# A change to a kernel

A Trainium2 kernel in raw Bass. Each change is traced through the code before it is run; then its result is given, and at the end why.

## The inputs

From the reference program:

~~~python
kernel_name = 'mk_sandwich_d1_jaxref_r4_36eee2'
~~~

The reference program's inputs, by name, type and shape:

~~~text
L0_attn_x: float32 [4, 1024, 512]
L0_attn_w_qkv: float32 [1536, 512]
L0_attn_b_qkv: float32 [1536]
L0_attn_w_out: float32 [512, 512]
L0_attn_b_out: float32 [512]
L0_ffn_gate_w: float32 [512, 1536]
L0_ffn_up_w: float32 [512, 1536]
L0_ffn_down_w: float32 [1536, 512]
L0_ffn_gate_scale: float32 [1536]
L0_ffn_up_scale: float32 [1536]
L0_ffn_down_scale: float32 [512]
~~~

## The kernel

This version passes the check below. Parts that the changes do not touch are left out, as marked.

~~~python
from contextlib import ExitStack
import numpy as np
import concourse.bass as bass
from concourse import mybir
F32 = mybir.dt.float32
F16 = mybir.dt.float16
U32 = mybir.dt.uint32
ALU = mybir.AluOpType
ACT = mybir.ActivationFunctionType
AX = mybir.AxisListType
P = 128
D = 512
KT = D // P
I = 1536
IT = I // P
H = 16
DH = D // H
HG = P // DH
TOK = 256
T = TOK // P
# ... lines 21 to 28 left out
def sandwich(nc, x, w_qkv_t, b_qk, b_v, w_out_t, b_out, gate_w, up_w, down_w, gate_s, up_s, down_s,
             mask_c, decay_q_c, decay_k_c, lam_c, eye_c, out):
    units = x.shape[0] // TOK
    per_seq = 1024 // TOK
    chunks = T * per_seq
    x_u = x.rearrange("(n t p) d -> n p t d", t=T, p=P)
    out_u = out.rearrange("(n t p) d -> n t p d", t=T, p=P)
    with ExitStack() as ctx:
        def sb(name, shape, dt=F32):
            return ctx.enter_context(nc.sbuf_tensor(name, shape, dt))
        def sem(name):
            return ctx.enter_context(nc.semaphore(name))
        dram_qk = nc.dram_tensor("dram_qk", [units, 2, 2, P, KT * TOK], F16, kind="Internal").ap()
        dram_kd = nc.dram_tensor("dram_kd", [units, 2, P, KT * TOK], F16, kind="Internal").ap()
        dram_v = nc.dram_tensor("dram_v", [units, T, P, 2 * D], F16, kind="Internal").ap()
        w_pool = sb("w_pool", [P, KT * 3 * D])
        w_halves = w_pool[:, :].bitcast(F16).rearrange("p (s k n) -> p s k n", s=2, k=KT)
        wqkv_hi, wqkv_lo = w_halves[:, 0], w_halves[:, 1]
        h_hl = w_pool[:, 0:3072].bitcast(F16).rearrange("p (s k t) -> p s k t", s=2, k=IT)
        sil = w_pool[:, 3072:3584].rearrange("p (j t) -> p j t", j=2)
        y2 = w_pool[:, 3584:4608].rearrange("p (t d) -> p t d", t=T)
        h32 = w_pool[:, 4608:5632].rearrange("p (i n) -> p i n", i=2)
        wout_hl = sb("wout_hl", [P, 2, KT, D], F16)
        gate_q = sb("gate_q", [P, KT, I], F16)
        up_q = sb("up_q", [P, KT, I], F16)
        down_q = sb("down_q", [P, IT, D], F16)
# ... lines 55 to 59 left out
        bv = sb("bv", [P, D])
        bo = sb("bo", [P, D])
        ds_t = sb("ds_t", [P, D])
        gs_t = sb("gs_t", [P, IT])
        us_t = sb("us_t", [P, IT])
# ... lines 65 to 67 left out
        eps_t = sb("eps_t", [P, 2, T])
        qk_hl = sb("qk_hl", [P, 2, 2 * KT, TOK], F16)
        q32 = sb("q32", [P, 2, 2, TOK])
        kd32 = sb("kd32", [P, KT, TOK])
        kd_hl = sb("kd_hl", [P, 2, KT, TOK], F16)
        v32 = sb("v32", [P, T, D])
        vv = sb("vv", [P, T, 2 * D], F16)
        att_pool = sb("att_pool", [P, KT * 3 * D])
        f_pool = sb("f_pool", [P, 8192])
        pr_hl = att_pool[:, 4096:KT * 3 * D].bitcast(F16).rearrange("p (s h c) -> p s h c", s=2, h=H)
# ... lines 78 to 80 left out
        kt_0 = sb("kt_0", [P, T, 2, D], F16)
        vva_0 = sb("vva_0", [P, T, 2 * D], F16)
# ... lines 83 to 87 left out
        qn_pool = sb("qn_pool", [P, 2 * KT * TOK])
# ... lines 89 to 96 left out
        x_first = f_magic[0][:, 0:KT * TOK].rearrange("p (k t) -> p k t", k=KT)
        p32 = sb("p32", [P, 2, D])
        o32 = sb("o32", [P, T, D])
        o_t = sb("o_t", [P, 2, KT, TOK], F16)
        o_scale = sb("o_scale", [P, 2, 5, T])
        xr = sb("xr", [P, 3, T, D])
        y32 = sb("y32", [P, T, D])
        hl_1 = sb("hl_1", [P, T, 2, D], F16)
        stats = sb("stats", [P, 4, T, 6])
        mv = sb("mv", [P, 4, T, 2])
        rstd = sb("rstd", [P, 4, 3, T])
        bank = [ctx.enter_context(nc.psum_tensor(f"bank{n}", [P, D], F32)) for n in range(6)]
        att = ctx.enter_context(nc.psum_tensor("att", [P, 2 * D], F32))
        b_gate, b_up = bank[0], bank[1]
        b_t = [bank[2][:, :], bank[3][:, :]]
        b_s = [bank[4], bank[5]]
        b_y = [att[:, 0:D], att[:, D:2 * D]]
# ... lines 114 to 138 left out
        v_spilled = [sem(f"v_spilled{t}") for t in range(T)]
        stored = [sem(f"stored{t}") for t in range(T)]
        qk_mm, v_mm, score_mm, carry_mm, state_mm, att_mm = (
            sem("qk_mm"), sem("v_mm"), sem("score_mm"), sem("carry_mm"), sem("state_mm"), sem("att_mm"))
        out_mm, gate_mm, up_mm, down_mm = sem("out_mm"), sem("gate_mm"), sem("up_mm"), sem("down_mm")
        x_hi_d, x_lo_d = sem("x_hi_d"), sem("x_lo_d")
        q_d, q_hi_d, q_lo_d = sem("q_d"), sem("q_hi_d"), sem("q_lo_d")
        k_hi_d, k_lo_d, kd_d, kd_hi_d, kd_lo_d = (
            sem("k_hi_d"), sem("k_lo_d"), sem("kd_d"), sem("kd_hi_d"), sem("kd_lo_d"))
        v_d, v_hi_d, v_lo_d = sem("v_d"), sem("v_hi_d"), sem("v_lo_d")
        p_d, p_hi_d, p_lo_d = sem("p_d"), sem("p_hi_d"), sem("p_lo_d")
        state_0, carry_d, state_dec, state_u, state_hi_d, state_lo_d = (
            sem("state_0"), sem("carry_d"), sem("state_dec"), sem("state_u"), sem("state_hi_d"), sem("state_lo_d"))
        o_half_d, o_d, o_max_d, o_exp_d, o_div_d, o_mul_d, o_hi_d, o_lo_d = (
# ... lines 153 to 158 stand in the diff
        mv_d = [sem(f"mv_d{n}") for n in range(4)]
        ve_d = [sem(f"ve_d{n}") for n in range(4)]
        pow_d = [sem(f"pow_d{n}") for n in range(4)]
        rs_d = [sem(f"rs_d{n}") for n in range(4)]
        nrm_d = [sem(f"nrm_d{n}") for n in range(4)]
        N_TAB, N_SCL = 3, 3
        LN_X, LN_Y, LN_X1, LN_Y2 = range(4)
        def at_least(engine, done, count):
            if count > 0:
                engine.wait_ge(done, count)
        def piece_in(n):
            w, k = (gate_w, up_w, down_w)[n // 4], n % 4
            if n < 8:
                return w[k * P:(k + 1) * P, :]
            return w[3 * k * P:3 * (k + 1) * P, :].rearrange("(c p) n -> p c n", p=P)
        def stage_for(n):
            return f_stage[n % 3] if n < 8 else f_stage[n % 3].rearrange("p (c n) -> p c n", n=D)
        def piece_out(n):
            if n < 8:
                return (gate_q, up_q)[n // 4][:, n % 4]
            return down_q[:, 3 * (n % 4):3 * (n % 4) + 3].rearrange("p c n -> p (c n)")
        UNIT_STEPS = {6: ((0, 0),), 7: ((0, 1),), 8: ((0, 2),), 9: ((0, 3),),
                      11: ((1, 0),), 12: ((1, 1), (1, 2)), 13: ((1, 3),)}
        def x_src(n):
            return xr[:, n % 2]
# ... lines 184 to 187 left out
        x_odd = xr[:, 2].rearrange("p t d -> p (t d)").bitcast(F16).rearrange("p (s k t) -> p s k t", s=2, k=KT)
# ... lines 189 to 193 left out
            return x_turned[n % 2], 32 * (n // 2 + 1)
        def qk_bank(n, i):
            if n < LEAD:
                return (b_t + b_y)[i]
            return (b_gate, b_up)[i % 2][:, :]
        def v_bank(n, t):
            return b_s[t][:, :] if n < LEAD else (b_gate, b_up)[t][:, :]
        def att_out(part):
            return att[:, :].rearrange("p (h s d) -> p h s d", s=2, d=DH)[:, :, part]
        def heads(g):
            return slice(HG * g, HG * (g + 1))
        def by_head(half):
            return half.rearrange("p (h c) -> p h c", h=HG)
        def over_d(table):
# ... lines 208 to 213 stand in the diff
            return slice(DH * j, DH * (j + 1))
        def has_carry(s, c):
            return (T * s + c) % chunks != 0
        def has_state(s, c):
            return (T * s + c) % chunks != chunks - 1
        def carries(s, c):
            n = T * s + c
            return n - (n + chunks - 1) // chunks
        def states(s, c):
            n = T * s + c
            return n - n // chunks
        block = ctx.enter_context(nc.Block())
        @block.sync
        def _(sp):
# ... lines 228 to 259 left out
            def spill_q(n):
                sp.wait_ge(q_lo_d, 2 * n + 2)
                for part in range(2):
                    sp.dma_start(dram_qk[n, 0, part], qk_hl[:, part, 0:KT].rearrange("p k t -> p (k t)")
                                 ).then_inc(q_spilled, 16)
            def spill_k(n):
                sp.wait_ge(k_lo_d, 2 * n + 2)
                for part in range(2):
                    sp.dma_start(dram_qk[n, 1, part], qk_hl[:, part, KT:2 * KT].rearrange("p k t -> p (k t)")
                                 ).then_inc(k_spilled, 16)
            def spill_kd(n):
                sp.wait_ge(kd_lo_d, 2 * n + 2)
                for part in range(2):
                    sp.dma_start(dram_kd[n, part], kd_hl[:, part].rearrange("p k t -> p (k t)")
# ... lines 274 to 293 left out
            def load_q(s):
                for part in range(2):
                    sp.dma_start(qn[:, s % 2, part].rearrange("p k t -> p (k t)"), dram_qk[s, 0, part]
# ... lines 297 to 317 left out
            def load_xr(s):
# ... lines 319 to 324 left out
                sp.dma_start(xr[:, s % 3], x_u[s]).then_inc(xr_in[s % 3], 16)
            def store(v, t):
                sp.wait_ge(fin_d, 2 * v + t + 1)
                sp.dma_start(out_u[v, t], y2[:, t]).then_inc(stored[t], 16)
# ... lines 329 to 347 left out
            for t, landed in enumerate((x_first_in, x_in[0])):
# ... lines 349 to 385 left out
            for s in range(2, units + 2):
                u, v = s - 1, s - 2
                if s == 2:
                    spill_v(units - 1)
                    spill_kd(units - 1)
                if v >= 1:
                    store(v - 1, 0)
                if s + 1 < units:
                    load_unit(s + 1)
                if v >= 1:
                    store(v - 1, 1)
                if s < units:
                    load_xr(s)
                if u < units:
                    turn_x1(u)
# ... lines 401 to 409 stand in the diff
                nc.scalar.activation(dst, src, ACT.Copy, scale=small[:, 11:12]).then_inc(w_hi_d, 1)
            def normalised(ln, dst, src, t):
                return nc.scalar.activation(dst, src, ACT.Identity, scale=rstd[:, ln, 0, t:t + 1],
                                            bias=rstd[:, ln, 1, t:t + 1])
            def x_normalise_tile(n, t):
                act.wait_ge(rs_d[LN_X], n + 2 if n else t + 1)
                normalised(LN_X, x_src(n)[:, t], x_src(n)[:, t], t).then_inc(nrm_d[LN_X], 1)
            def x_normalise(n):
                for t in range(T):
                    x_normalise_tile(n, t)
            def x_hi_tile(n, t):
                act.wait_ge(nrm_d[LN_X], 2 * n + t + 1)
                nc.scalar.copy(x_half(n)[:, t, 0], x_src(n)[:, t]).then_inc(x_hi_d, 1)
            def x_first_tile(t):
# ... lines 424 to 431 left out
            def q_hi(n, i):
# ... lines 433 to 436 left out
                for j in range(2):
                    o = 2 * i + j
                    ins = nc.scalar.activation(q32[:, i, j], qk_bank(n, i)[:, j * TOK:(j + 1) * TOK],
# ... lines 440 to 446 left out
            def k_hi(n, i):
                act.wait_ge(qk_mm, 4 * n + i + 1)
                at_least(act, k_spilled, 32 * n)
                for j in range(2):
                    o = 2 * i + j
                    ins = nc.scalar.activation(qk_hl[:, 0, o], qk_bank(n, i)[:, j * TOK:(j + 1) * TOK],
# ... lines 453 to 500 left out
            def y_normalise(u, t):
                act.wait_ge(rs_d[LN_Y], 2 * u + t + 1)
                normalised(LN_Y, y32[:, t], y32[:, t], t).then_inc(nrm_d[LN_Y], 1)
            def x1_hi(u, t):
                act.wait_ge(rs_d[LN_X1], 2 * u + t + 1)
                act.wait_ge(o_turned[t], 16 * (u + 1))
                normalised(LN_X1, y32[:, t], xr[:, u % 3, t], t).then_inc(nrm_d[LN_X1], 1)
                normalised(LN_X1, hl_1[:, t, 0], xr[:, u % 3, t], t).then_inc(x1_hi_d, 1)
            def y2_normalise(v, t):
                act.wait_ge(rs_d[LN_Y2], 2 * v + t + 1)
                normalised(LN_Y2, y2[:, t], y2[:, t], t).then_inc(nrm_d[LN_Y2], 1)
            def silu(v, i):
                act.wait_ge(gate_mm, 6 * v + i + 1)
                if i:
                    act.wait_ge(h_d, 6 * v + i)
                for j in range(2):
                    ins = nc.scalar.activation(sil[:, j], b_gate[:, j * TOK:(j + 1) * TOK], ACT.Silu,
                                               scale=gs_t[:, 2 * i + j:2 * i + j + 1])
                ins.then_inc(silu_d, 1)
            def h_hi(v, i):
                act.wait_ge(h_d, 6 * v + i + 1)
                nc.scalar.copy(h_hl[:, 0, 2 * i:2 * i + 2].rearrange("p k t -> p (k t)"),
# ... lines 523 to 526 left out
            nc.scalar.activation(small[:, 63:64], eps_t[:, 0, 0:1], ACT.Silu)
# ... lines 528 to 536 left out
            act.dma_start(ds_t[:, :], down_s).then_inc(scl_in, 16)
            act.wait_ge(w_scale_d, 1)
            for part in (1, 2, 0):
                for half in range(2):
                    w_hi(third(wqkv_hi, part, half), third(w_stage, part, half))
                if part == 1:
# ... lines 543 to 587 left out
                probs_hi(1, 0, 1)
                k_hi(n, 2)
                y_normalise(0, 1)
                k_hi(n, 3)
                x1_hi(0, 0)
                probs_hi(1, 1, 0)
                x1_hi(0, 1)
                probs_hi(1, 1, 1)
                state_hi(1, 1)
                kd_hi(n)
                v_hi(n)
                o_hi(1)
            def slot(s):
                n, u, v = s + LEAD, s - 1, s - 2
                attends, projects = s < units, u < units
# ... lines 603 to 608 stand in the diff
                if attends:
                    probs_hi(s, 0, 1)
                silu(v, 1)
                if v >= 1:
                    y2_normalise(v - 1, 1)
                h_hi(v, 1)
                if projects:
                    y_normalise(u, 0)
                silu(v, 2)
                if projects:
                    y_normalise(u, 1)
                h_hi(v, 2)
                silu(v, 3)
                if attends:
                    probs_hi(s, 1, 0)
                if projects:
                    x1_hi(u, 0)
                h_hi(v, 3)
                if attends:
                    probs_hi(s, 1, 1)
                silu(v, 4)
                if projects:
                    x1_hi(u, 1)
                h_hi(v, 4)
                silu(v, 5)
                if attends:
                    state_hi(s, 1)
# ... lines 636 to 647 stand in the diff
                pe.wait_ge(eps_d, 3)
                pe.wait_ge(row_sum_d, 1)
                nc.tensor.matmul(b_gate[:, 0:4], ones, row_sum[:, :], start=True, stop=True).then_inc(row_sum_mm, 1)
            def spread(out, col):
                return nc.tensor.matmul(out, small[:, col:col + 1].to_broadcast([P, P]), eye, start=True, stop=True)
            def spread_w_max():
                pe.wait_ge(w_max, 1)
                spread(b_gate[:, 0:P], 5).then_inc(w_max_all, 1)
            def spread_wout_max():
                pe.wait_ge(wout_max, 1)
                for n in range(3):
                    ins = spread(b_up[:, n * P:(n + 1) * P], 20 + n)
                ins.then_inc(wout_max_all, 1)
            def constant_products(count):
                for n in range(count):
                    nc.tensor.matmul(b_up[:, 0:2 * P], warm[:, 0:P], warm, start=True, stop=True)
            def turn_first(t):
                pe.wait_ge(nrm_d[LN_X], t + 1)
# ... lines 666 to 668 left out
            def project_first(o):
                for k in range(KT):
                    ins = nc.tensor.matmul(qk_bank(0, o // 2)[:, o % 2 * TOK:(o % 2 + 1) * TOK],
# ... lines 672 to 675 left out
            def project_qk(n, i):
# ... lines 677 to 689 left out
                for j in range(2):
                    o = 2 * i + j
                    for k in range(KT):
                        if n == 0 and i == 2 and j == 0 and k % 2 == 0:
                            pe.wait_ge(w_lo_d, k // 2 + 1)
                        for q, (a, b) in enumerate(((0, 0), (0, 1), (1, 0))):
                            ins = nc.tensor.matmul(qk_bank(n, i)[:, j * TOK:(j + 1) * TOK],
# ... lines 697 to 700 left out
            def project_v(n, t):
# ... lines 702 to 707 left out
                for k in range(KT):
                    for q, (a, b) in enumerate(((0, 0), (0, 1), (1, 0))):
                        ins = nc.tensor.matmul(v_bank(n, t), x_mov(n)[:, b, k, t * P:(t + 1) * P],
                                               (wqkv_hi, wqkv_lo)[a][:, k, 2 * D:3 * D],
# ... lines 712 to 725 left out
            def carry_and_state(s, c):
# ... lines 727 to 734 left out
                if has_carry(s, c):
                    pe.wait_ge(state_lo_d, states(s, c))
                    for g in range(KT):
                        for n, (a, b) in enumerate(((0, 0), (0, 1), (1, 0))):
# ... lines 739 to 742 left out
                if has_state(s, c):
                    v_halves = vva[s % 2][:, c].rearrange("p (h s d) -> p h s d", h=H, s=2)
                    k_cols = kt[s % 2][:, c].rearrange("t s (f g) -> t s g f", g=KT)
                    for g in range(KT):
                        for n, (a, b) in enumerate(((0, 0), (0, 1), (1, 0))):
# ... lines 748 to 767 left out
            def project(u, t):
# ... lines 769 to 773 left out
                for k in range(KT):
                    for n, (a, b) in enumerate(((0, 0), (0, 1), (1, 0))):
# ... lines 776 to 778 left out
            def gate_up(v, i):
                if i == 0:
                    pe.wait_ge(x1_turned, 32 * (v + 1))
                    if v:
                        pe.wait_ge(y2_d, 2 * v - 1)
# ... lines 784 to 787 left out
                for w, b, done in ((gate_q, b_gate, gate_mm), (up_q, b_up, up_mm)):
                    if done is up_mm:
                        if i:
                            pe.wait_ge(h_d, 6 * v + i)
                        else:
                            at_least(pe, y2_d, 2 * v)
                    for j in range(2):
                        o = 2 * i + j
                        for k in range(KT):
                            for part in range(2):
                                ins = nc.tensor.matmul(b[:, j * TOK:(j + 1) * TOK], w[:, k, o * P:(o + 1) * P],
                                                       x1_hl[:, v % 2, part, k], start=(k == 0 and part == 0),
                                                       stop=(k == KT - 1 and part == 1))
                    ins.then_inc(done, 1)
            def down(v, t, first, last):
                for k in range(first, last):
                    if t == 0 and k == 0:
                        pe.wait_ge(silu_d, 6 * v + 6)
                        pe.wait_ge(h_lo_d, 6 * v + 4)
                    elif t == 0 and k == IT - 4:
                        pe.wait_ge(h_lo_d, 6 * v + 5)
                    elif t == 0 and k == IT - 2:
                        pe.wait_ge(h_hi_d, 6 * v + 6)
                        pe.wait_ge(h_lo_d, 6 * v + 6)
                    elif t and k == 0:
                        pe.wait_ge(h_d, 6 * v + 6)
                    for part in range(2):
                        ins = nc.tensor.matmul((b_gate, b_up)[t][:, :], h_hl[:, part, k, t * P:(t + 1) * P],
                                               down_q[:, k], start=(k == 0 and part == 0),
# ... lines 817 to 822 stand in the diff
                if k:
                    project_qk(k, 0)
                    project_qk(k, 1)
                project_qk(k, 2)
                project_qk(k, 3)
                if k == 12:
                    sum_rows()
                project_v(k, 0)
                project_v(k, 1)
            def first_slot():
                scores(0, 0, 0)
                carry_and_state(0, 0)
                project_qk(LEAD, 0)
                scores(0, 0, 1)
                project_qk(LEAD, 1)
# ... lines 838 to 864 left out
            def slot(s):
# ... lines 866 to 877 left out
                gate_up(v, 2)
                if attends:
                    attend(s, 0)
                    scores(s, 1, 0)
                gate_up(v, 3)
                if attends:
                    scores(s, 1, 1)
                gate_up(v, 4)
                if attends:
                    carry_and_state(s, 1)
                gate_up(v, 5)
                if attends:
                    attend(s, 1)
                if projects:
                    for first, last in ((0, IT - 2), (IT - 2, IT)):
# ... lines 893 to 900 stand in the diff
            turn_first(0)
            constant_products(6)
            turn_first(1)
            constant_products(12)
            pe.wait_ge(x_first_d, 2)
            for k in range(KT):
                pe.wait_ge(w_in[k], 16)
            project_first(0)
            spread_w_max()
            project_first(1)
            project_first(2)
            project_first(3)
            for k in range(LEAD):
                ahead(k)
# ... lines 915 to 919 left out
        def _(pool):
            def inverse_std(ln, val, cols):
                nc.gpsimd.tensor_tensor(rstd[:, ln, 2, cols], mv[:, ln, cols, 1], eps_t[:, 0, cols],
                                        ALU.add).then_inc(ve_d[ln], 1)
                pool.wait_ge(ve_d[ln], val)
                nc.gpsimd.tensor_tensor(rstd[:, ln, 0, cols], rstd[:, ln, 2, cols], eps_t[:, 1, cols],
                                        ALU.pow).then_inc(pow_d[ln], 1)
                pool.wait_ge(pow_d[ln], val)
                for t in range(T)[cols]:
                    ins = nc.gpsimd.tensor_scalar(rstd[:, ln, 1, t:t + 1], mv[:, ln, t, 0:1], -1.0,
                                                  rstd[:, ln, 0, t:t + 1], ALU.mult, ALU.mult)
                ins.then_inc(rs_d[ln], 1)
            def inverse_std_x(n):
                pool.wait_ge(mv_d[LN_X], 2 * n + 2)
                at_least(pool, nrm_d[LN_X], 2 * n)
                inverse_std(LN_X, n + 2, slice(0, T))
            def inverse_std_first(t):
                pool.wait_ge(mv_d[LN_X], t + 1)
                inverse_std(LN_X, t + 1, slice(t, t + 1))
            def inverse_std_of(ln, u, t):
                pool.wait_ge(mv_d[ln], 2 * u + t + 1)
                at_least(pool, x1_hi_d if ln == LN_X1 else nrm_d[ln], 2 * (u - 1) + t + 1)
                inverse_std(ln, 2 * u + t + 1, slice(t, t + 1))
            def x_lo(n):
                for t in range(T):
                    pool.wait_ge(x_hi_d, 2 * n + t + 1)
                    nc.gpsimd.tensor_tensor(x_half(n)[:, t, 1], x_src(n)[:, t], x_half(n)[:, t, 0], ALU.subtract
                                            ).then_inc(x_lo_d, 1)
            def q_lo(n, i):
                pool.wait_ge(q_hi_d, 2 * n + i + 1)
                nc.gpsimd.tensor_tensor(qk_hl[:, 1, 2 * i:2 * i + 2].rearrange("p k t -> p (k t)"),
                                        q32[:, i].rearrange("p k t -> p (k t)"),
                                        qk_hl[:, 0, 2 * i:2 * i + 2].rearrange("p k t -> p (k t)"),
                                        ALU.subtract).then_inc(q_lo_d, 1)
            def kd_lo_half(n, i):
                pool.wait_ge(kd_hi_d, 2 * n + i + 1)
                nc.gpsimd.tensor_tensor(kd_hl[:, 1, 2 * i:2 * i + 2].rearrange("p k t -> p (k t)"),
                                        kd32[:, 2 * i:2 * i + 2].rearrange("p k t -> p (k t)"),
                                        kd_hl[:, 0, 2 * i:2 * i + 2].rearrange("p k t -> p (k t)"),
                                        ALU.subtract).then_inc(kd_lo_d, 1)
# ... lines 960 to 962 left out
            def v_lo(n):
                for t in range(T):
                    pool.wait_ge(v_hi_d, 2 * n + t + 1)
                    halves = vv[:, t].rearrange("p (h s d) -> p h s d", h=H, s=2)
                    nc.gpsimd.tensor_tensor(halves[:, :, 1], v32[:, t].rearrange("p (h d) -> p h d", h=H),
                                            halves[:, :, 0], ALU.subtract).then_inc(v_lo_d, 1)
            def state_decay(s, c):
# ... lines 970 to 972 left out
                if has_carry(s, c):
                    nc.gpsimd.tensor_tensor(state_d[:, :], state[:, :], over_e(lam[:, :]), ALU.mult
# ... lines 975 to 977 left out
            def probs_lo_block(s, c, g):
                pool.wait_ge(p_hi_d, 8 * s + 4 * c + g + 1)
                nc.gpsimd.tensor_tensor(pr_hl[:, 1, heads(g)], by_head(p32[:, g % 2]),
                                        pr_hl[:, 0, heads(g)], ALU.subtract).then_inc(p_lo_d, 1)
            def probs_lo(s, c, half):
                for g in range(2 * half, 2 * half + 2):
                    probs_lo_block(s, c, g)
            def residual(u, t):
                pool.wait_ge(nrm_d[LN_Y], 2 * u + t + 1)
                pool.wait_ge(xr_in[u % 3], 16 * (u // 3 + 1))
                nc.gpsimd.tensor_tensor(xr[:, u % 3, t], xr[:, u % 3, t], y32[:, t], ALU.add).then_inc(x1_d, 1)
            def x1_lo(u, t):
                pool.wait_ge(x1_hi_d, 2 * u + t + 1)
                nc.gpsimd.tensor_tensor(hl_1[:, t, 1], y32[:, t], hl_1[:, t, 0], ALU.subtract).then_inc(x1_lo_d, 1)
            def h_lo(v, i):
                pool.wait_ge(h_hi_d, 6 * v + i + 1)
# ... lines 994 to 999 stand in the diff
            nc.gpsimd.memset(eps_t[:, 0, :], EPS).then_inc(eps_d, 1)
            nc.gpsimd.memset(eps_t[:, 1, :], -0.5).then_inc(eps_d, 1)
            nc.gpsimd.memset(ones, 1.0).then_inc(eps_d, 1)
            nc.gpsimd.memset(state_hl[:, :], 0.0).then_inc(state_0, 1)
            pool.wait_ge(eps_d, 3)
            for t in range(T):
                inverse_std_first(t)
            x_lo(0)
            inverse_std_x(1)
            x_lo(1)
            def ahead(k):
                if k + 2 < units:
                    inverse_std_x(k + 2)
                if k:
# ... lines 1014 to 1019 left out
                if k == 12:
                    pool.wait_ge(norms_d, 2)
                    nc.gpsimd.tensor_tensor(small[:, 51:52], small[:, 50:51], eps_t[:, 1, 0:1], ALU.pow
# ... lines 1023 to 1040 left out
            def second_slot():
# ... lines 1042 to 1046 left out
                inverse_std_of(LN_Y, 0, 0)
                residual(0, 0)
                probs_lo_block(1, 0, 2)
                inverse_std_of(LN_Y, 0, 1)
                probs_lo_block(1, 0, 3)
                residual(0, 1)
                inverse_std_of(LN_X1, 0, 0)
                state_decay(1, 1)
                inverse_std_of(LN_X1, 0, 1)
# ... lines 1056 to 1059 left out
            def slot(s):
# ... lines 1061 to 1070 left out
                if v >= 1:
                    inverse_std_of(LN_Y2, v - 1, 1)
                if attends:
                    probs_lo(s, 0, 1)
                if v >= 1:
                    final(v - 1, 1)
                h_lo(v, 1)
                if projects:
                    inverse_std_of(LN_Y, u, 0)
                    inverse_std_of(LN_Y, u, 1)
# ... lines 1081 to 1083 left out
                if projects:
                    inverse_std_of(LN_X1, u, 0)
                if attends:
                    state_decay(s, 1)
                    probs_lo(s, 1, 0)
                if projects:
                    inverse_std_of(LN_X1, u, 1)
                    x1_lo(u, 0)
                h_lo(v, 3)
                if attends:
                    probs_lo(s, 1, 1)
                if projects:
                    x1_lo(u, 1)
                h_lo(v, 4)
                h_lo(v, 5)
                inverse_std_of(LN_Y2, v, 0)
                final(v, 0)
            first_slot()
# ... lines 1102 to 1109 stand in the diff
            def link(ins):
                links[0] += 1
                ins.then_inc(chain, 1)
                dve.wait_ge(chain, links[0])
            def col(a, n=1):
                return small[:, a:a + n]
            def power_of_two(dst, src, low, high):
                link(nc.vector.tensor_scalar(dst.bitcast(U32), src.bitcast(U32), EXPONENT, None, ALU.bitwise_and))
                link(nc.vector.tensor_scalar(dst, dst, low, high, ALU.max, ALU.min))
            def prepare_qkv():
                dve.wait_ge(bias_in, 16)
                link(nc.vector.tensor_reduce(col(7), bqk[:, :], AX.X, ALU.max, apply_absolute_value=True))
                nc.vector.tensor_scalar(col(4), col(7), 1.0 / 256.0, None, ALU.mult)
                for k in range(KT):
                    dve.wait_ge(w_in[k], 16)
# ... lines 1125 to 1130 left out
                link(nc.vector.tensor_reduce(col(6), b_gate[:, 0:P], AX.X, ALU.max))
                power_of_two(col(9), col(6), 2.0 ** -30, 2.0 ** 35)
                link(nc.vector.tensor_scalar(col(10), col(9), 2.0 ** -5, None, ALU.mult))
                nc.vector.reciprocal(col(11), col(10)).then_inc(w_scale_d, 1)
                dve.wait_ge(w_scale_d, 1)
                link(nc.vector.tensor_scalar(bqk[:, :], bqk[:, :], col(11), None, ALU.mult))
                for n, part in enumerate((1, 2, 0)):
                    for half in range(2):
                        w_lo(2 * n + half, third(wqkv_lo, part, half), third(wqkv_hi, part, half),
                             third(w_stage, part, half))
                dve.wait_ge(bv_in, 16)
                link(nc.vector.tensor_scalar(bv[:, :], bv[:, :], col(11), None, ALU.mult))
                link(nc.vector.tensor_tensor(col(12), col(10), col(10), ALU.mult))
                link(nc.vector.scalar_tensor_tensor(out=col(13), in0=col(12), scalar=2.0 ** P_SHIFT, in1=col(10),
                                                    op0=ALU.mult, op1=ALU.mult))
            def w_lo(n, lo, hi, src):
                dve.wait_ge(w_hi_d, n + 1)
                nc.vector.scalar_tensor_tensor(out=lo, in0=src, scalar=col(11), in1=hi, op0=ALU.mult,
                                               op1=ALU.subtract).then_inc(w_lo_d, 1)
            def magic(n):
# ... lines 1151 to 1157 left out
                nc.vector.tensor_scalar(buf, buf, E4M3_TINY, E4M3_MAGIC, ALU.max, ALU.mult).then_inc(f_magic_d, 1)
            def rounded_sum(n):
                dve.wait_ge(f_magic_d, n + 1)
                nc.vector.tensor_tensor(f_stage[n % 3], f_stage[n % 3], f_magic[n % 2], ALU.add).then_inc(f_sum_d, 1)
            def rounded(n):
                dve.wait_ge(f_sum_d, n + 1)
                nc.vector.tensor_tensor(piece_out(n), f_stage[n % 3], f_magic[n % 2], ALU.subtract
# ... lines 1165 to 1172 left out
            def scale_wout():
                dve.wait_ge(wout_max_all, 1)
                link(nc.vector.tensor_reduce(col(36, 3), b_up[:, 0:3 * P].rearrange("p (n q) -> p n q", n=3), AX.X,
                                             ALU.max))
                power_of_two(col(16), col(36), 2.0 ** -60, 2.0 ** 100)
                link(nc.vector.tensor_scalar(col(17), col(16), 2.0 ** -13, None, ALU.mult))
                nc.vector.tensor_tensor(col(13), col(13), col(17), ALU.mult)
                nc.vector.reciprocal(col(18), col(17)).then_inc(wout_scale_d, 1)
                dve.wait_ge(wout_scale_d, 1)
            def split_wout():
                dve.wait_ge(wout_hi_d, 1)
                nc.vector.scalar_tensor_tensor(out=wout_hl[:, 1], in0=wout_stage, scalar=col(18),
                                               in1=wout_hl[:, 0], op0=ALU.mult, op1=ALU.subtract
# ... lines 1186 to 1191 left out
            def row_sums():
                dve.wait_ge(row_max_d, 12)
                link(nc.vector.tensor_reduce(col(24), row_max[:, :], AX.X, ALU.max))
                link(nc.vector.tensor_scalar(col(25), col(24), E4M3_OVER, 0.0, ALU.mult, ALU.mult))
                link(nc.vector.tensor_tensor(row_max[:, 0:8], row_max[:, 0:8], row_max[:, 0:8], ALU.mult))
                link(nc.vector.tensor_reduce(row_sum[:, 0:2], row_max[:, 0:8].rearrange("p (w k) -> p w k", w=2), AX.X,
                                             ALU.add))
                nc.vector.tensor_scalar(row_sum[:, 2:4], row_sum[:, 0:2], 0.0, col(25), ALU.mult, ALU.add
                                        ).then_inc(row_sum_d, 1)
            def norms():
                dve.wait_ge(row_sum_mm, 1)
                nc.vector.tensor_scalar(col(26, 4), b_gate[:, 0:4], 1.0, None, ALU.mult).then_inc(norms_d, 1)
                dve.wait_ge(norms_d, 1)
                link(nc.vector.tensor_scalar(col(24), col(26), 2.0 ** -60, None, ALU.add))
                nc.vector.tensor_scalar(col(50), col(27), 2.0 ** -60, col(24), ALU.add, ALU.mult).then_inc(norms_d, 1)
            def scale_h():
                dve.wait_ge(root_d, 1)
                link(nc.vector.reciprocal(col(52), col(51)))
                link(nc.vector.tensor_tensor(col(53), col(37), col(38), ALU.mult))
                link(nc.vector.scalar_tensor_tensor(out=col(54), in0=col(52), scalar=float(D), in1=col(53),
                                                    op0=ALU.mult, op1=ALU.mult))
                power_of_two(col(55), col(54), 2.0 ** -60, 2.0 ** 100)
                link(nc.vector.tensor_scalar(col(56), col(55), 2.0 ** -14, None, ALU.mult))
                link(nc.vector.reciprocal(col(57), col(56)))
                nc.vector.tensor_scalar(us_t[:, :], us_t[:, :], col(57), None, ALU.mult)
                link(nc.vector.tensor_scalar(ds_t[:, :], ds_t[:, :], col(56), col(28), ALU.mult, ALU.add))
            def moments(ln, val, src, t):
                nc.vector.bn_stats(stats[:, ln, t], src).then_inc(bn_d[ln], 1)
                dve.wait_ge(bn_d[ln], val)
                if ln == LN_X:
                    at_least(dve, rs_d[ln], (val - 1) // 2 + 1 if val > T else 0)
                else:
                    at_least(dve, rs_d[ln], val - T)
                nc.vector.bn_aggr(mv[:, ln, t], stats[:, ln, t]).then_inc(mv_d[ln], 1)
# ... lines 1226 to 1229 left out
            def k_lo(n, i):
# ... lines 1231 to 1236 left out
                for j in range(2):
                    o = 2 * i + j
                    half = qk_bank(n, i)[:, j * TOK:(j + 1) * TOK]
                    ins = nc.vector.scalar_tensor_tensor(
                        out=kd32[:, o - KT].rearrange("p (t c) -> p t c", t=T),
                        in0=half.rearrange("p (t c) -> p t c", t=T), scalar=bqk[:, o:o + 1],
                        in1=decay_k[:, o - KT].unsqueeze(1).to_broadcast([P, T, P]), op0=ALU.add, op1=ALU.mult)
                ins.then_inc(kd_d, 1)
                for j in range(2):
                    o = 2 * i + j
                    ins = nc.vector.scalar_tensor_tensor(out=qk_hl[:, 1, o], in0=qk_bank(n, i)[:, j * TOK:(j + 1) * TOK],
                                                         scalar=bqk[:, o:o + 1], in1=qk_hl[:, 0, o],
                                                         op0=ALU.add, op1=ALU.subtract)
                ins.then_inc(k_lo_d, 1)
            def v_sum(n, t):
                dve.wait_ge(v_mm, 2 * n + t + 1)
                at_least(dve, v_lo_d, 2 * (n - 1) + t + 1)
                nc.vector.tensor_tensor(v32[:, t], v_bank(n, t), bv[:, :], ALU.add).then_inc(v_d, 1)
            def masked(s, c, half):
                for g in range(2 * half, 2 * half + 2):
                    dve.wait_ge(score_mm, 8 * s + 4 * c + g + 1)
                    at_least(dve, p_lo_d, 8 * s + 4 * c + g - 1)
                    nc.vector.tensor_tensor(by_head(p32[:, g % 2]), by_head(b_s[g % 2][:, :]),
                                            mask[:, heads(g)], ALU.mult).then_inc(p_d, 1)
            def o_heads(c):
                return o32[:, c].rearrange("p (h d) -> p h d", d=DH)
            def carry_and_state(s, c):
                if has_carry(s, c):
                    dve.wait_ge(carry_mm, carries(s, c) + 1)
                    at_least(dve, o_lo_d, 2 * s)
                    nc.vector.tensor_tensor(o_heads(c), b_t[0].rearrange("p (h d) -> p h d", d=DH),
                                            over_d(decay_q[:, :]), ALU.mult).then_inc(carry_d, 1)
                if has_state(s, c):
# ... lines 1270 to 1273 left out
                    for j in range(HG):
                        r = strip(j)
                        ins = nc.vector.tensor_tensor(
                            state[r], b_t[1][r, :].rearrange("p (g n) -> p g n", g=KT)[:, :, r],
                            state_d[r], ALU.add)
                    ins.then_inc(state_u, 1)
            def state_lo(s, c):
# ... lines 1281 to 1283 left out
                for j in range(HG):
                    r = strip(j)
                    ins = nc.vector.scalar_tensor_tensor(out=state_hl[r, 1, :, r], in0=state[r],
                                                         scalar=2.0 ** -STATE_SHIFT, in1=state_hl[r, 0, :, r],
                                                         op0=ALU.mult, op1=ALU.subtract)
                ins.then_inc(state_lo_d, 1)
            def out_sum(s, c):
                n = 2 * s + c + 1
                dve.wait_ge(att_mm, n)
                if has_carry(s, c):
                    dve.wait_ge(carry_d, carries(s, c) + 1)
                    ins = nc.vector.tensor_tensor(o_heads(c), att_out(0), o_heads(c), ALU.add)
                else:
                    at_least(dve, o_lo_d, 2 * s)
                    ins = nc.vector.tensor_scalar(o_heads(c), att_out(0), 1.0, None, ALU.mult)
                ins.then_inc(o_half_d, 1)
                dve.wait_ge(o_half_d, n)
                nc.vector.tensor_tensor(o_heads(c), att_out(1), o_heads(c), ALU.add).then_inc(o_d, 1)
# ... lines 1302 to 1305 left out
            def scale_o(s, tiles, val):
# ... lines 1307 to 1310 left out
                dve.wait_ge(o_exp_d, val)
                nc.vector.tensor_scalar(sc[:, 2], sc[:, 1], 2.0 ** -60, 2.0 ** -14, ALU.max, ALU.mult
                                        ).then_inc(o_div_d, 1)
                dve.wait_ge(o_div_d, val)
                nc.vector.tensor_scalar(sc[:, 4], sc[:, 2], col(13), None, ALU.mult)
                nc.vector.reciprocal(sc[:, 3], sc[:, 2]).then_inc(o_mul_d, 1)
            def o_lo_tile(s, c):
                dve.wait_ge(o_hi_d, 2 * s + c + 1)
                nc.vector.scalar_tensor_tensor(out=hl_1[:, c, 1], in0=o32[:, c],
                                               scalar=o_scale[:, s % 2, 3, c:c + 1], in1=hl_1[:, c, 0],
                                               op0=ALU.mult, op1=ALU.subtract).then_inc(o_lo_d, 1)
# ... lines 1322 to 1324 left out
            def y_moments(u, t):
                dve.wait_ge(out_mm, 2 * u + t + 1)
                at_least(dve, x1_lo_d, 2 * (u - 1) + t + 1)
                nc.vector.scalar_tensor_tensor(out=y32[:, t], in0=b_y[t], scalar=o_scale[:, u % 2, 4, t:t + 1],
                                               in1=bo[:, :], op0=ALU.mult, op1=ALU.add).then_inc(y_d, 1)
                dve.wait_ge(y_d, 2 * u + t + 1)
                moments(LN_Y, 2 * u + t + 1, y32[:, t], t)
            def x1_moments(u, t):
                dve.wait_ge(x1_d, 2 * u + t + 1)
                moments(LN_X1, 2 * u + t + 1, xr[:, u % 3, t], t)
            def product(v, i):
                dve.wait_ge(up_mm, 6 * v + i + 1)
                dve.wait_ge(silu_d, 6 * v + i + 1)
                if i >= 2:
                    dve.wait_ge(h_lo_d, 6 * v + i - 1)
                for j in range(2):
                    ins = nc.vector.scalar_tensor_tensor(out=h32[:, i % 2, j * TOK:(j + 1) * TOK],
                                                         in0=b_up[:, j * TOK:(j + 1) * TOK],
                                                         scalar=us_t[:, 2 * i + j:2 * i + j + 1], in1=sil[:, j],
                                                         op0=ALU.mult, op1=ALU.mult)
                ins.then_inc(h_d, 1)
            def y2_scale(v, t):
                dve.wait_ge(down_mm, 2 * v + t + 1)
# ... lines 1348 to 1353 stand in the diff
            for t, landed in enumerate((x_first_in, x_in[0])):
                dve.wait_ge(landed, 16)
                moments(LN_X, t + 1, x_src(0)[:, t], t)
            prepare_qkv()
            def ahead(k):
                if k + 2 < units:
                    moments_x(k + 2)
                if k < 12:
                    magic(k)
                    rounded_sum(k)
                if k == 1:
                    limits()
                if k == 3:
                    scale_wout()
                if k == 5:
# ... lines 1369 to 1387 left out
            def first_slot():
# ... lines 1389 to 1398 left out
                scale_o(0, slice(0, 1), 1)
# ... lines 1400 to 1405 left out
                scale_o(0, slice(1, T), T)
# ... lines 1407 to 1409 left out
            def second_slot():
# ... lines 1411 to 1430 left out
                scale_o(1, slice(0, T), 3)
                o_lo(1)
            def slot(s):
# ... lines 1434 to 1439 left out
                if v >= 1:
                    y2_moments(v - 1, 1)
# ... lines 1442 to 1461 left out
                if attends:
                    carry_and_state(s, 1)
                product(v, 5)
                if attends:
                    out_sum(s, 1)
                    o_max(s, 1)
                    scale_o(s, slice(0, T), s + 2)
                    state_lo(s, 1)
                    o_lo(s)
                y2_scale(v, 0)
                if v < units - 1:
                    y2_scale(v, 1)
                y2_moments(v, 0)
            first_slot()
# ... lines 1476 to 1483 stand in the diff
    lam = np.exp(-slopes).astype(np.float64)
    pos = np.arange(P, dtype=np.float64)
    diff = pos[None, :] - pos[:, None]
    mask = np.where(diff[:, None, :] >= 0, lam[None, :, None] ** np.maximum(diff, 0.0)[:, None, :], 0.0)
    shift = np.ceil(np.log2(49152.0 ** 2 / (1 - lam) / 65504.0))
    def rows(a):
        return a.reshape(H // HG, HG).repeat(DH, axis=1).T
    return {
        "mask_c": mask * 2.0 ** -P_SHIFT,
        "decay_q_c": lam[None, :] ** (pos[:, None] + 1) * 2.0 ** (shift[None, :] - P_SHIFT),
        "decay_k_c": rows(lam)[:, :, None] ** (P - 1 - pos) * rows(2.0 ** (STATE_SHIFT - shift))[:, :, None],
        "lam_c": rows(lam ** P),
        "eye_c": np.eye(P),
    }
def kernel(L0_attn_x, L0_attn_w_qkv, L0_attn_b_qkv, L0_attn_w_out, L0_attn_b_out, L0_ffn_gate_w, L0_ffn_up_w,
# ... lines 1499 to 1507 left out
    laid = {
        "x": x.reshape(-1, D),
        "w_qkv_t": np.asarray(L0_attn_w_qkv).T,
        "b_qk": columns(b_qkv),
        "b_v": rows(b_qkv[2 * D:]),
# ... lines 1513 to 1528 left out
    args["out"] = nc.dram_tensor("out_x", (x.shape[0] * x.shape[1], D), F32, kind="ExternalOutput").ap()
# ... lines 1530 to 1532 left out
~~~

## The check

Each version is built for the chip and then run in the instruction-level simulator with its race detector on. The run must end, and the outputs must be finite and agree with the reference within bounds. A version can fail by a data race, a semaphore race, a deadlock, NaN or inf, wrong values, a read of memory that it has not written, or a refusal by the build. The simulator fills memory that was never written with NaN and refuses most reads of bytes that still belong to an earlier tile.

## Change 1, to the kernel above

~~~diff
--- before.py
+++ after.py
@@ -153,6 +153,7 @@
             sem("o_half_d"), sem("o_d"), sem("o_max_d"), sem("o_exp_d"), sem("o_div_d"), sem("o_mul_d"),
             sem("o_hi_d"), sem("o_lo_d"))
         y_d, x1_d, x1_hi_d, x1_lo_d = sem("y_d"), sem("x1_d"), sem("x1_hi_d"), sem("x1_lo_d")
+        centred_d, last_d = sem("centred_d"), sem("last_d")
         silu_d, h_d, h_hi_d, h_lo_d, y2_d, fin_d = (
             sem("silu_d"), sem("h_d"), sem("h_hi_d"), sem("h_lo_d"), sem("y2_d"), sem("fin_d"))
         bn_d = [sem(f"bn_d{n}") for n in range(4)]
@@ -208,6 +209,9 @@
             return table.unsqueeze(2).to_broadcast([P, H, DH])
         def over_e(table):
             return table.unsqueeze(2).to_broadcast([P, KT, DH])
+        last_tile = out_u[units - 1, T - 1]
+        def cols(h):
+            return slice(h * D // 2, (h + 1) * D // 2)
         def third(w, part, half):
             return w[:, 2 * half:2 * half + 2, part * D:(part + 1) * D]
         def strip(j):
@@ -401,9 +405,10 @@
                 if s < units:
                     turn_o(s)
             store(units - 1, 0)
-            store(units - 1, 1)
-            for t in range(T):
-                sp.wait_ge(stored[t], 16 * units)
+            sp.wait_ge(last_d, 2)
+            sp.dma_start(last_tile[:, cols(1)], y2[:, 1, cols(1)]).then_inc(stored[1], 16)
+            sp.wait_ge(stored[0], 16 * units)
+            sp.wait_ge(stored[1], 16 * (units + 1))
         @block.scalar
         def _(act):
             def w_hi(dst, src):
@@ -603,6 +608,8 @@
                 if attends:
                     probs_hi(s, 0, 0)
                 silu(v, 0)
+                if v == units - 1:
+                    y2_normalise(v - 1, 0)
                 if attends:
                     state_hi(s, 0)
                 h_hi(v, 0)
@@ -636,12 +643,14 @@
                 h_hi(v, 5)
                 if attends:
                     o_hi(s)
-                y2_normalise(v, 0)
+                if v != units - 2:
+                    y2_normalise(v, 0)
             first_slot()
             second_slot()
             for s in range(2, units + 2):
                 slot(s)
-            y2_normalise(units - 1, 1)
+            act.wait_ge(last_d, 1)
+            act.dma_start(last_tile[:, cols(0)], y2[:, 1, cols(0)]).then_inc(stored[1], 16)
         @block.tensor
         def _(pe):
             def sum_rows():
@@ -817,6 +826,16 @@
                                                stop=(k == IT - 1 and part == 1))
                 if last == IT:
                     ins.then_inc(down_mm, 1)
+            def down_by_halves(v):
+                pe.wait_ge(h_d, 6 * v + 6)
+                for h, b in enumerate((b_up, b_gate)):
+                    if h:
+                        pe.wait_ge(y2_d, 2 * v + 1)
+                    for k in range(IT):
+                        for part in range(2):
+                            ins = nc.tensor.matmul(b[:, cols(h)], h_hl[:, part, k, P:TOK], down_q[:, k, cols(h)],
+                                                   start=(k == 0 and part == 0), stop=(k == IT - 1 and part == 1))
+                    ins.then_inc(down_mm, 1)
             def ahead(k):
                 if k == 3:
                     spread_wout_max()
@@ -893,8 +912,8 @@
                         for t in range(T):
                             down(v, t, first, last)
                 else:
-                    for t in range(T):
-                        down(v, t, 0, IT)
+                    down(v, 0, 0, IT)
+                    down_by_halves(v)
             pe.wait_ge(eps_d, 3)
             constant_products(40)
             pe.wait_ge(eye_in, 16)
@@ -994,6 +1013,12 @@
                 nc.gpsimd.tensor_tensor(h_hl[:, 1, 2 * i:2 * i + 2].rearrange("p k t -> p (k t)"), h32[:, i % 2],
                                         h_hl[:, 0, 2 * i:2 * i + 2].rearrange("p k t -> p (k t)"),
                                         ALU.subtract).then_inc(h_lo_d, 1)
+            def last_root(val):
+                nc.gpsimd.tensor_tensor(rstd[:, LN_Y2, 2, 1:2], mv[:, LN_Y2, 1:2, 1], eps_t[:, 0, 1:2],
+                                        ALU.add).then_inc(ve_d[LN_Y2], 1)
+                pool.wait_ge(ve_d[LN_Y2], val)
+                nc.gpsimd.tensor_tensor(rstd[:, LN_Y2, 0, 1:2], rstd[:, LN_Y2, 2, 1:2], eps_t[:, 1, 1:2],
+                                        ALU.pow).then_inc(pow_d[LN_Y2], 1)
             def final(v, t):
                 pool.wait_ge(nrm_d[LN_Y2], 2 * v + t + 1)
                 nc.gpsimd.tensor_tensor(y2[:, t], xr[:, v % 3, t], y2[:, t], ALU.add).then_inc(fin_d, 1)
@@ -1102,8 +1127,9 @@
             second_slot()
             for s in range(2, units + 2):
                 slot(s)
-            inverse_std_of(LN_Y2, units - 1, 1)
-            final(units - 1, 1)
+            pool.wait_ge(mv_d[LN_Y2], 2 * units)
+            pool.wait_ge(nrm_d[LN_Y2], 2 * units - 2)
+            last_root(2 * units)
         @block.vector
         def _(dve):
             links = [0]
@@ -1348,6 +1374,24 @@
                 at_least(dve, stored[t], 16 * v)
                 nc.vector.tensor_tensor(y2[:, t], (b_gate, b_up)[t][:, :], ds_t[:, :], ALU.mult
                                         ).then_inc(y2_d, 1)
+            def last_part(h):
+                dve.wait_ge(down_mm, 2 * units + h)
+                nc.vector.tensor_tensor(y2[:, 1, cols(h)], (b_up, b_gate)[h][:, cols(h)], ds_t[:, cols(h)], ALU.mult).then_inc(y2_d, 1)
+                dve.wait_ge(y2_d, 2 * units + h)
+                nc.vector.bn_stats(stats[:, LN_Y, h], y2[:, 1, cols(h)]).then_inc(bn_d[LN_Y2], 1)
+            def last_tile_out():
+                dve.wait_ge(bn_d[LN_Y2], 2 * units + 1)
+                dve.wait_ge(rs_d[LN_Y2], 2 * units - 2)
+                nc.vector.bn_aggr(mv[:, LN_Y2, 1], stats[:, LN_Y]).then_inc(mv_d[LN_Y2], 1)
+                dve.wait_ge(mv_d[LN_Y2], 2 * units)
+                nc.vector.tensor_scalar(y2[:, 1], y2[:, 1], mv[:, LN_Y2, 1, 0:1], None, ALU.subtract).then_inc(centred_d, 1)
+                dve.wait_ge(centred_d, 1)
+                dve.wait_ge(pow_d[LN_Y2], 2 * units)
+                for h in range(2):
+                    nc.vector.scalar_tensor_tensor(out=y2[:, 1, cols(h)], in0=y2[:, 1, cols(h)],
+                                                   scalar=rstd[:, LN_Y2, 0, 1:2],
+                                                   in1=xr[:, (units - 1) % 3, 1, cols(h)], op0=ALU.mult, op1=ALU.add
+                                                   ).then_inc(last_d, 1)
             def y2_moments(v, t):
                 dve.wait_ge(y2_d, 2 * v + t + 1)
                 moments(LN_Y2, 2 * v + t + 1, y2[:, t], t)
@@ -1476,8 +1520,11 @@
             second_slot()
             for s in range(2, units + 2):
                 slot(s)
-            y2_scale(units - 1, 1)
-            y2_moments(units - 1, 1)
+            dve.wait_ge(stored[1], 16 * (units - 1))
+            dve.wait_ge(mv_d[LN_Y], 2 * units)
+            for h in range(2):
+                last_part(h)
+            last_tile_out()
 def constants():
     first = 2.0 ** (-2.0 ** (-(np.log2(H) - 3)))
     slopes = np.array([first ** (i + 1) for i in range(H)], dtype=np.float32)
~~~

### Trace

1. Hunks in order.
 - Semaphores `centred_d` and `last_d` are added.
 - `last_tile` and `cols(h)` (0:256, 256:512) are added.
 - SP's tail replaces `store(units - 1, 1)` with a half-tile DMA, and raises the final wait on `stored[1]`.
 - ACT moves `y2_normalise(units-2, 0)` from the end of slot v=units-2 to after `silu(units-1, 0)`. Its tail becomes a DMA of cols(0).
 - PE gains `down_by_halves`, using `b_up`, `b_gate`, `down_mm` and `y2_d`.
 - Pool gains `last_root`, which replaces the last `inverse_std_of` and `final`.
 - DVE gains `last_part` and `last_tile_out`, which use `stats[:, LN_Y]`, `mv`, `y2[:, 1]` and `xr`.

2. Does the ACT move deadlock? Write U for units. Pool at the end of slot v=U-2 runs `inverse_std_of(LN_Y2, U-2, 0)`, then `final(U-2, 0)`, which waits for nrm_d at 2U-3. ACT supplies that only after `silu(U-1, 0)`, which waits for gate_mm 6(U-1)+1. PE's `gate_up(U-1, 0)` needs x1_turned 32U and y2_d 2U-3. The x1 halves for u=U-1 come from Pool's `x1_lo(u, 1)`, which stands before `final` in the same slot. SP's `turn_x1(U-1)` is in slot s=U, behind stores of unit U-3 only. The value y2_d 2U-3 is `y2_scale(U-2, 0)`, which waits for stored[0] at 16(U-2), the stores up to U-3. None of these needs Pool past its blocked `final`. Lines 784-787 and the bodies of the turns are left out. On the printed lines the chain is open-ended, so no cycle.

3. Is the order of nrm_d[LN_Y2] kept? ACT now emits (U-3,1), (U-2,0), (U-2,1), (U-1,0): the first in slot v=U-2, the next two in slot v=U-1 with `y2_normalise(v - 1, 1)` later, the last at the slot's end since v != U-2. The totals are 2U-4, 2U-3, 2U-2, 2U-1, the values that the `final` calls name. The deferred call reads rstd column 0. Pool rewrites it for U-1 only after nrm_d reaches 2(U-2)+1 = 2U-3, which is that call's own increment. y2[:, 0] is rewritten by `y2_scale(U-1, 0)` only after stored[0] reaches 16(U-1), which follows fin_d from `final(U-2, 0)`.

4. PE tail, v=U-1. `down(v, 0, 0, IT)` waits for silu_d 6v+6 and ends with h_lo_d 6v+6, so all of h_hl is written. It fills `b_gate` and brings down_mm to 2U-1. `down_by_halves` waits for h_d 6v+6, so `product(v, 5)` has finished with `b_up`. With h=0 it writes b_up[:, 0:256] and down_mm becomes 2U. With h=1 it waits for y2_d at 2v+1 = 2U-1. Before the tail y2_d is exactly 2(U-1)+1 after `y2_scale(U-1, 0)`, which is the reader of `b_gate`. It then writes b_gate[:, 256:512], and down_mm is 2U+1.

5. Operands: h_hl has 6144 fp16 per partition = 2·12·256, so P:TOK is the second token tile, 128 columns. `down_q[:, k, cols(h)]` is 256 wide, and the output is [128, 256] inside one bank. Each half has a first matmul with start. The PSUM page says this clears bits over the whole bank, but no other group is open there, and data already read is not needed.

6. Bank conflicts: while PE writes `b_up`, DVE may read `b_gate` in `y2_scale(U-1, 0)`. While PE writes `b_gate`, DVE may read `b_up` in `last_part(0)`. These are different banks. `last_part(h)` waits for down_mm 2U+h and picks `(b_up, b_gate)[h][:, cols(h)]`, the same bank and columns as the writer. One input is in PSUM and one in SBUF, output fp32 in SBUF: legal.

7. y2[:, 1] before `last_part`: the wait stored[1] ≥ 16(U-1) covers the stores of units 0 to U-2, U-1 of them. So the old contents are out. Can the two new DMAs on stored[1] meet that wait early? They follow last_d, which follows this DVE wait, so they cannot.

8. Borrowed stats: `stats[:, LN_Y, h]` was last read by bn_aggr of LN_Y. mv_d[LN_Y] ≥ 2U is every `y_moments`, two per unit. Each bn_stats reads the half just written, after y2_d ≥ 2U+h. The counts are y2_d 2U, 2U+1. bn_d[LN_Y2] stands at 2U-1 after `y2_moments(U-1, 0)`, then 2U, 2U+1. The wait for 2U+1 covers both. The bn_aggr takes [P, 2, 6], two chunks of six over equal counts of 256, contiguous per partition. Mean and variance over 512 are the same quantity as before. The Trainium skill does not say how bn_aggr takes several chunks; the innermost record stays six wide, and the passing calls already aggregate such records.

9. mv[:, LN_Y2, 1] is overwritten after rs_d ≥ 2U-2, the increment of `inverse_std_of(LN_Y2, U-2, 1)`, its last reader. mv_d goes from 2U-1 to 2U, and both DVE and Pool wait for 2U.

10. Pool `last_root(2U)`: ve_d and pow_d stand at 2U-1 after (U-1, 0), so the waits for 2U are exact. nrm_d ≥ 2U-2 means ACT has read rstd for (U-2, 1). The GPSIMD page warns about reading what a different core wrote; here ve_d is waited for between the add and the pow. All operands are [P, 1] fp32 in SBUF. The negated mean is not needed, since DVE subtracts the mean itself. Pool and DVE only read mv together.

11. DVE finish: the centring subtract follows bn_d (both reads of y2 complete), y2_d and mv_d. Then centred_d and pow_d 2U are waited for, so no same-engine read goes unwaited, the case for which the VectorE page demands a semaphore. The result is (y2 - mean)·rstd + xr, the same as Identity followed by `final`. xr[(U-1)%3, 1] is the residual: `x1_hi` and the moments only read it, and DVE waited for x1_d 2U in `x1_moments`. `load_xr` runs for s < units only, so nothing overwrites it.

12. Output: ACT sends cols(0) at last_d 1 while DVE writes cols(1), disjoint bytes. SP sends cols(1) at last_d 2. Could the shared stored[1] be a semaphore race? The DMA page warns that two in-flight DMAs on one semaphore make an intermediate count ambiguous. The only remaining wait is for 16(U-1)+32 = 16(U+1), the full total, so partial counts cannot satisfy it. `stored[0]` ends at 16U.

13. Does the tail cycle? `last_tile_out` waits for pow_d, behind Pool's `final(U-1, 0)`, behind ACT's normalise of tile 0, behind Pool's rs_d 2U-1, behind `y2_moments(U-1, 0)`, which DVE issues before the tail. That closes forward. SP's `store(U-1, 0)` needs only fin_d 2U-1. The parameter `cols` in `inverse_std` shadows the new helper locally and harmlessly.

14. Weighing: no fault found. The riskiest new access is the write of b_gate[:, 256:512] while tile 0's product may still be read there. `pe.wait_ge(y2_d, 2 * v + 1)` closes it. Remaining doubts are the shared stored[1] under the detector and the two-chunk bn_aggr; both look sound. The forecast is a pass.

Verdict before the run: it passes the check (chance of passing: 88 in 100).

### Result

The version passed the check. It also gave the right result on a Trainium2 chip.

## Why change 1 passed

A near version failed with a data race:

~~~text
PsumBankConflict: PSUM bank conflict (core 0): DVE READ(bank1) and the earlier PE WRITE(bank1) both use PSUM bank 1, partitions 0-31, and nothing orders them: the earlier instruction is PE instruction #8411 and engine DVE is only synchronized with PE instructions through #8391.
Prior Instruction I-12320 :  PE Matmult out=[dt.float32@bank1_set+256:[[512, 128], [1, 256]]] in=[dt.float16@down_q_set+4864:[[6144, 128], [1, 256]], dt.float16@w_pool_set+5504:[[12288, 128], [1, 128]]] start_tensor_calc=False stop_tensor_calc=False tile_size=(128, 128) tile_position=(0, 0) 
[cut]
~~~

From that version to this one:

~~~diff
--- before.py
+++ after.py
@@ -829,8 +829,10 @@
             def down_by_halves(v):
                 pe.wait_ge(h_d, 6 * v + 6)
-                for h in range(2):
+                for h, b in enumerate((b_up, b_gate)):
+                    if h:
+                        pe.wait_ge(y2_d, 2 * v + 1)
                     for k in range(IT):
                         for part in range(2):
-                            ins = nc.tensor.matmul(b_up[:, cols(h)], h_hl[:, part, k, P:TOK], down_q[:, k, cols(h)],
+                            ins = nc.tensor.matmul(b[:, cols(h)], h_hl[:, part, k, P:TOK], down_q[:, k, cols(h)],
                                                    start=(k == 0 and part == 0), stop=(k == IT - 1 and part == 1))
                     ins.then_inc(down_mm, 1)
@@ -1375,5 +1377,5 @@
             def last_part(h):
                 dve.wait_ge(down_mm, 2 * units + h)
-                nc.vector.tensor_tensor(y2[:, 1, cols(h)], b_up[:, cols(h)], ds_t[:, cols(h)], ALU.mult).then_inc(y2_d, 1)
+                nc.vector.tensor_tensor(y2[:, 1, cols(h)], (b_up, b_gate)[h][:, cols(h)], ds_t[:, cols(h)], ALU.mult).then_inc(y2_d, 1)
                 dve.wait_ge(y2_d, 2 * units + h)
                 nc.vector.bn_stats(stats[:, LN_Y, h], y2[:, 1, cols(h)]).then_inc(bn_d[LN_Y2], 1)
~~~

The easiest place to break is the split of the last tile's down projection. `down_by_halves` computes half 1 on PE while DVE's `last_part(0)` reads half 0, and nothing makes PE wait for that read. The code keeps the two in different banks: half 0 goes to `b_up` and half 1 to `b_gate`, and `(b_up, b_gate)[h][:, cols(h)]` reads the matching bank.

Moving to `b_gate` brings its own hazard, because tile 0's product is read there by `y2_scale(units - 1, 0)`. `pe.wait_ge(y2_d, 2 * v + 1)` is 2·units − 1, that read's own increment. Before that, `pe.wait_ge(h_d, 6 * v + 6)` frees `b_up` from `product(v, 5)`.

The near version kept both halves in `b_up`. Its message shows the PE write at `bank1_set+256`, 256 columns wide, which is the half h = 1. The DVE read is not printed; it is likely `last_part(0)`, which was ordered only after half 0's `down_mm` increment. The columns are disjoint, but the PSUM page makes bank × quadrant the unit: two engines there at once raise `PSUM_COLLISION`, even at disjoint columns. The page supplies that rule, and the message applies it to partitions 0-31.

The trace in hindsight. The forecast was right. Steps 4 and 6 decided it: they place half 0 in `b_up` and half 1 in `b_gate`, with the `y2_d` wait at 2·units − 1. Step 2 rested in part on left-out lines (the turns, and more of `gate_up`), and called its chain open-ended only on the printed ones. The result settles the doubts left in step 14: the shared `stored[1]`, whose two new DMAs are awaited only at its full total, raised no semaphore race, and the two-record `bn_aggr` gave right values in the simulator and on the chip.

To carry over. When one PSUM product is split so that an engine can read the first part while PE writes the next, check that the parts lie in different banks or different quadrants, not just different columns, and that PE waits for the last reader of each bank × quadrant it reuses.
